# A change to a kernel

A Trainium2 kernel in raw Bass for eight cores. Each change is traced through the code before it is run; then its result is given, and at the end why.

## The inputs

From the reference program:

~~~python
kernel_name = 'mk_recurrent_d2_jaxref_r8_1193d6'
~~~

The reference program's inputs, by name, type and shape, before any split over the cores:

~~~text
L0_attn_x: float32 [2, 1024, 128]
L0_attn_wq: float32 [128, 128]
L0_attn_wk: float32 [128, 128]
L0_attn_wv: float32 [128, 128]
L0_attn_wo: float32 [128, 128]
L0_ffn_w_gate: float32 [352, 128]
L0_ffn_w_up: float32 [352, 128]
L0_ffn_w_down: float32 [128, 352]
L1_attn_w_qkvb: float32 [3088, 128]
L1_attn_w_o: float32 [128, 1024]
L1_attn_ln_g: float32 [128]
L1_attn_ln_b: float32 [128]
L1_ffn_Wr: float32 [128, 4]
L1_ffn_br: float32 [4]
L1_ffn_W1: float32 [4, 128, 512]
L1_ffn_b1: float32 [4, 512]
L1_ffn_W2: float32 [4, 512, 128]
L1_ffn_b2: float32 [4, 128]
~~~

## The kernel

This version passes the check below. Parts that the changes do not touch are left out, as marked.

~~~python
import concourse.bass as bass
from concourse import mybir
from contextlib import ExitStack
CORES = 8
P = 128
SEQS, SEQ, D = 2, 1024, 128
BLOCKS = SEQ // P
HALF = SEQ // 2
HB = BLOCKS // 2
CHUNKS = 4
CHUNK_TILES = [[(i, t) for i in (2 * n, 2 * n + 1) for t in range(SEQS)] for n in range(CHUNKS)]
DVE_TILES = (2, 0, 0, 0)
HEADS, DH = 16, 64
HD = HEADS * DH
FF0 = 352
BLK = 16
EXPERTS, FF1, TOPK = 4, 512, 2
FT = FF1 // P
NF = EXPERTS * FT
SMALL = HEADS + EXPERTS
NB = 3 * HD + SMALL
EPS = 1e-5
SCALE0 = float(D) ** -0.5
SCALE1 = float(DH) ** -0.5
def recurrent_d2_kernel(nc, x, w_attn0, w_gate_up, w_down, rope, w_qkvb, w_o, rows, w1, b1, w2, b2, out):
# ... lines 26 to 28 left out
    X_AX = mybir.AxisListType.X
    STEP = 2.0 ** 22 - 4.0
    ctx = ExitStack()
    with ctx:
# ... lines 33 to 44 left out
        ROPE = XN_ROPE[:, 2 * SEQ:4 * SEQ].rearrange("p (m s) -> p m s", m=2)
        KC, KS = KCS[:, 0, :, :], KCS[:, 1, :, :]
        PR, PT = PRT[:, 0, :, :], PRT[:, 1, :, :]
        WA = sb("WA", [P, 6, D])
        WVO = sb("WVO", [P, D])
        WGU_ALL = sb("WGU", [P, 2 * 3 * D])
        WGU = WGU_ALL[:, :].rearrange("p (n c k) -> p n c k", n=2, c=3)
        WD = sb("WD", [P, FF0])
        WGUT = sb("WGUT", [P, 2, FF0])
        WDT = sb("WDT", [P, 3, D])
        WB = sb("WB", [P, NB])
# ... lines 56 to 63 left out
        lower = sb("lower", [P, EXPERTS, EXPERTS])
# ... lines 65 to 71 left out
        QP = sb("QP", [P, 2, 2, SEQS, P])
        QR = sb("QR", [P, 2, SEQS, P])
# ... lines 74 to 78 left out
        q_x = quant_buffers("q_x", SEQS * D)
        q_w = quant_buffers("q_w", 2 * 3 * D)
        q_d = quant_buffers("q_d", FF0)
        q_h = quant_buffers("q_h", 2 * FF0)
        smax = sb("smax", [P, SEQS, 2])
        nmax = sb("nmax", [P, SEQS])
        rsum = sb("rsum", [P, SEQS, 2])
        rall = sb("rall", [P, SEQS])
        rinv = sb("rinv", [P, SEQS])
        AT = sb("AT", [P, SEQS, P])
        tg = sb("tg", [P, SEQS, FF0])
        sg = sb("sg", [P, SEQS, FF0])
# ... lines 91 to 100 left out
        tb = sb("tb", [P, SEQS, HEADS])
        sig = sb("sig", [P, SEQS, HEADS])
        nlg = sb("nlg", [P, SEQS, EXPERTS])
        nlmax = sb("nlmax", [P, SEQS])
        lexp = sb("lexp", [P, SEQS, EXPERTS])
        gt = sb("gt", [P, SEQS, EXPERTS, EXPERTS])
        eq = sb("eq", [P, SEQS, EXPERTS, EXPERTS])
        rank = sb("rank", [P, SEQS, EXPERTS])
        wsel = sb("wsel", [P, SEQS, EXPERTS])
        wsum = sb("wsum", [P, SEQS])
        gw = sb("gw", [P, SEQS, EXPERTS])
# ... lines 112 to 115 left out
        rs = sb("rs", [P, 4, HEADS])
        rr = sb("rr", [P, 4, HEADS])
        dots = sb("dots", [P, 4, HEADS])
        nd = sb("nd", [P, 4, HEADS])
        zz = sb("zz", [P, 3, HEADS])
        rz = sb("rz", [P, 3, HEADS])
        cc = sb("cc", [P, 10, HEADS])
        OX = sb("OX", [P, HD])
        OV = WB[:, 0:2 * HD].rearrange("p (t c) -> p t c", t=SEQS)
        OT = XNT
        hT = sb("hT", [P, 8, SEQS * P])
        mo = sb("mo", [P, 2, SEQS, D])
        tm = sb("tm", [P, SEQS, D])
        gm = sb("gm", [P, SEQS, D])
# ... lines 130 to 138 left out
        HH = pb("HH", [P, 1024])
        YY = pb("YY", [P, 1024])
        XT_SLOTS = (R0[:, 0:512], R0[:, 512:1024], R1[:, 0:512], R1[:, 512:1024])
        K_SLOTS = (HH[:, 512:1024], YY[:, 0:512], R0[:, 0:512], R0[:, 512:1024])
        S_SLOTS = (R1, HH)
        HQ_SLOTS = (YY[:, 512:1024], R0[:, 512:1024])
        GU_SLOTS = (YY, R0)
        QK_SLOTS = (R1, R0, HH, R1)
        V_SLOTS = (YY, R0)
        DOWN = (YY[:, 0:D], HH[:, 512:512 + D])
# ... lines 149 to 154 left out
        x_in = [sem(f"x_in{n}") for n in range(CHUNKS)]
        wgu_in, wd_in, wa_in = sem("wgu_in"), sem("wd_in"), sem("wa_in")
# ... lines 157 to 159 left out
        ident_zeroed, const_ready = sem("ident_zeroed"), sem("const_ready")
# ... lines 161 to 164 left out
        wvo_done, wvo_ready = sem("wvo_done"), sem("wvo_ready")
        q_done, q_prod, qr_ready = sem("q_done"), sem("q_prod"), sem("qr_ready")
        k_done, kc_ready, ks_ready = sem("k_done"), sem("kc_ready"), sem("ks_ready")
        xq_ready, xqT_done, xqT_copied = sem("xq_ready"), sem("xqT_done"), sem("xqT_copied")
        x_scaled, x_sized, w_scaled, w_sized = sem("x_scaled"), sem("x_sized"), sem("w_scaled"), sem("w_sized")
        h_scaled, h_sized = sem("h_scaled"), sem("h_sized")
        d_scaled, d_sized = sem("d_scaled"), sem("d_sized")
        x_rounded, w_inverse, w_rounded = sem("x_rounded"), sem("w_inverse"), sem("w_rounded")
# ... lines 173 to 175 left out
        scores_done, nmax_ready, p_ready = sem("scores_done"), sem("nmax_ready"), sem("p_ready")
        pT_done, pT_copied = sem("pT_done"), sem("pT_copied")
        at_done, at_copied, s_done = sem("at_done"), sem("at_copied"), sem("s_done")
        gu_done, gate_tanh, h_read, hq_ready = sem("gu_done"), sem("gate_tanh"), sem("h_read"), sem("hq_ready")
# ... lines 180 to 182 left out
        small_done, beta_tanh, logits_read = sem("small_done"), sem("beta_tanh"), sem("logits_read")
        logits_ready, lexp_ready, gates_ready = sem("logits_ready"), sem("lexp_ready"), sem("gates_ready")
        qk_done, qk_relu, qk_exp, feat_ready = sem("qk_done"), sem("qk_relu"), sem("qk_exp"), sem("feat_ready")
        prod_ready = sem("prod_ready")
        v_done = sem("v_done")
        o0_ready, v1_read, o1_ready = sem("o0_ready"), sem("v1_read"), sem("o1_ready")
        oT_done, oT_copied, wo_done = sem("oT_done"), sem("oT_copied"), sem("wo_done")
        mlp1_done, hT_ready, mlp2_done = sem("mlp1_done"), sem("hT_ready"), sem("mlp2_done")
# ... lines 191 to 220 left out
        def _(pool):
# ... lines 222 to 231 left out
            def chunk_rstd(n):
                cols = slice(4 * n, 4 * n + 4)
                pool.wait_ge(var_ready, n + 1)
# ... lines 235 to 251 stand in the diff
            by_block(q_d, 3, WD[:, :], FF0 // BLK).then_inc(d_scaled, 1)
            pool.wait_ge(d_rounded, 1)
            by_block(q_d, 1, WD[:, :], FF0 // BLK).then_inc(wd_quant, 1)
            for t in range(SEQS):
                pool.wait_ge(var1_ready, t + 1)
                gp.tensor_tensor(rstd1[:, t:t + 1], ve1[:, t:t + 1], minus_half[:, 0:1], ALU.pow).then_inc(rstd1_ready, 1)
            def product(n, f0, f1):
# ... lines 259 to 267 stand in the diff
            for t in range(SEQS):
                rstd_out(t)
        @block.scalar
        def _(act):
            sc = nc.scalar
            for n in (1, 3):
                act.dma_start(X[:, 2 * n:2 * n + 2, :, :], x[:, 2 * n:2 * n + 2, :, :]).then_inc(x_in[n], 16)
            act.dma_start(WA[:, :, :], w_attn0).then_inc(wa_in, 16)
# ... lines 276 to 284 stand in the diff
            def copy_xnT(n):
                act.wait_ge(xnT_done, n + 1)
                sc.activation(XNT[:, :, 2 * n:2 * n + 2, :], XT_SLOTS[n].rearrange("p (t i k) -> p t i k", t=SEQS, i=2),
                              ACT.Copy).then_inc(xnT_ready, 1)
            def size(q, src, b0, width):
                return sc.activation(q[4][:, b0:b0 + width], src, ACT.Abs, scale=STEP)
            def size_weights():
                act.wait_ge(w_scaled, 1)
                size(q_w, WGU_ALL[:, :], 0, 2 * 3 * D).then_inc(w_sized, 1)
            def size_w_down():
                act.wait_ge(d_scaled, 1)
                size(q_d, WD[:, :], 0, FF0).then_inc(d_sized, 1)
# ... lines 297 to 317 stand in the diff
            size_w_down()
            copy_wguT(0, 0)
            copy_wguT(1, 1)
            def gate(t):
                act.wait_ge(gu_done, t + 1)
                sc.activation(tg[:, t, :], GU_SLOTS[t][:, 0:FF0], ACT.Tanh, scale=0.5).then_inc(gate_tanh, 1)
            def exp_scores(t, h):
                act.wait_ge(nmax_ready, t + 1)
                sc.activation(PR[:, t, h * HALF:h * HALF + HALF], S_SLOTS[t][:, h * 512:h * 512 + 512], ACT.Exp,
                              bias=nmax[:, t:t + 1], scale=SCALE0, accum_out=rsum[:, t, h:h + 1]).then_inc(p_ready, 1)
            def copy_pT(t):
                act.wait_ge(pT_done, 2 * t + 1)
                sc.activation(PT[:, t, 0:HALF], S_SLOTS[t][:, 0:512], ACT.Copy).then_inc(pT_copied, 1)
# ... lines 331 to 333 left out
            def copy_pT1(t):
                act.wait_ge(pT_done, 2 * t + 2)
                sc.activation(PT[:, t, HALF:SEQ], S_SLOTS[t][:, 512:1024], ACT.Copy).then_inc(pT_copied, 1)
            def copy_hidden(t):
                act.wait_ge(hqT_done, t + 1)
                sc.activation(hqT[:, 0:2, t, :], HQ_SLOTS[t][:, 0:2 * P].rearrange("p (c k) -> p c k", c=2), ACT.Copy).then_inc(hqT_copied, 1)
                sc.activation(hqT[0:96, 2, t, :], HQ_SLOTS[t][0:96, 2 * P:3 * P], ACT.Copy).then_inc(hqT_copied, 1)
            def tanh_down(t):
                act.wait_ge(down_done, t + 1)
                sc.activation(td[:, t, :], DOWN[t], ACT.Tanh, scale=0.5).then_inc(down_tanh, 1)
            def copy_x1T(t):
                act.wait_ge(x1T_done, t + 1)
                sc.activation(x1T[:, t, :], X1T_SLOTS[t], ACT.Copy).then_inc(x1T_ready, 1)
# ... lines 347 to 371 stand in the diff
            def exp(n):
# ... lines 373 to 381 stand in the diff
            act.wait_ge(small_done, 1)
            sc.activation(tb[:, :, :], SM[:, :, 0:HEADS], ACT.Tanh, scale=0.5).then_inc(beta_tanh, 1)
# ... lines 384 to 389 left out
            def copy_oT(t, half):
                act.wait_ge(oT_done, 2 * t + half + 1)
                sc.activation(OT[:, t, 4 * half:4 * half + 4, :].rearrange("p c k -> p (c k)"),
                              OT_SLOTS[t][:, half * 512:half * 512 + 512], ACT.Copy).then_inc(oT_copied, 1)
            for f in range(NF):
                act.wait_ge(mlp1_done, f + 1)
                if f >= 8:
                    act.wait_ge(mlp2_done, f // FT - 1)
                sc.activation(hT[:, f % 8, :], H[f], ACT.Gelu, bias=B1[:, f:f + 1]).then_inc(hT_ready, 1)
            act.wait_ge(gwT_done, 1)
# ... lines 400 to 410 stand in the diff
            steps = [0]
            def mark(ins):
                steps[0] += 1
                ins.then_inc(dve_step, 1)
                return steps[0]
            def need(step):
                dve.wait_ge(dve_step, step)
            def link(ins):
                need(mark(ins))
            def blocks(ap):
                return ap.rearrange("p (n k) -> p n k", k=BLK)
            def one_statistic(col):
                return v.bn_stats(st[:, col, :], X[:, col // 2, col % 2, :])
            def statistics(n):
                dve.wait_ge(x_in[n], 16)
                for col in range(4 * n, 4 * n + 4):
                    last = one_statistic(col)
                return mark(last)
            def moments(n, step):
# ... lines 430 to 436 stand in the diff
                cols = slice(4 * n, 4 * n + 4)
                v.scalar_tensor_tensor(nmr[:, cols], mv[:, cols, 0], -1.0, rstd[:, cols], ALU.mult, ALU.mult).then_inc(nmr_ready, 1)
                for i, t in CHUNK_TILES[n][:DVE_TILES[n]]:
                    col = 2 * i + t
                    v.tensor_scalar(XN[:, i, t, :], X[:, i, t, :], mv[:, col, 0:1], rstd[:, col:col + 1],
                                    ALU.subtract, ALU.mult).then_inc(xn_dve, 1)
            def block_max(q, src, b):
                return v.tensor_reduce(q[0][:, b], blocks(src), axis=X_AX, op=ALU.max, apply_absolute_value=True)
            def block_scale(q, b):
                return v.tensor_scalar(q[1][:, b], q[0][:, b], 1.0 / 6.0, 1e-12, ALU.mult, ALU.max)
            def block_inverse(q, b):
                return v.reciprocal(q[3][:, b], q[1][:, b])
            def times(q, part, dst, src, b):
                n = b.stop - b.start
# ... lines 451 to 495 stand in the diff
                dve.wait_ge(k_done, n + 1)
                dve.wait_ge(rope_in[n // 2], 16)
                return v.tensor_tensor(dst[:, :, chunk(n)], by_seq(K_SLOTS[n]),
                                       ROPE[:, table, chunk(n)].unsqueeze(1).broadcast_to([P, SEQS, 2 * P]), ALU.mult)
            def cosine(n):
# ... lines 501 to 529 stand in the diff
                return mark(v.tensor_reduce(smax[:, t, h:h + 1], S_SLOTS[t][:, h * 512:h * 512 + 512], axis=X_AX, op=ALU.max))
            def row_max(t, step):
                need(step)
                v.tensor_scalar(nmax[:, t:t + 1], smax[:, t, 0:1], smax[:, t, 1:2], -SCALE0, ALU.max, ALU.mult).then_inc(nmax_ready, 1)
# ... lines 534 to 541 stand in the diff
            def times_up(t):
                v.tensor_tensor(sg[:, t, :], sg[:, t, :], GU_SLOTS[t][:, 512:512 + FF0], ALU.mult).then_inc(h_read, 1)
            nb = FF0 // BLK
            b, e = [slice(t * nb, t * nb + nb) for t in range(SEQS)], [slice(t * FF0, t * FF0 + FF0) for t in range(SEQS)]
            def half_scales(t):
                ins = v.tensor_scalar(q_h[2][:, b[t]], q_h[0][:, b[t]], 1.0 / 6.0, 2e-12, ALU.mult, ALU.max)
                step = mark(ins)
                v.tensor_scalar(q_h[1][:, b[t]], q_h[0][:, b[t]], 0.5 / 6.0, 1e-12, ALU.mult, ALU.max)
# ... lines 550 to 589 stand in the diff
            def attention_gated(t):
# ... lines 591 to 594 left out
            def variance(t):
# ... lines 596 to 598 left out
                v.tensor_scalar(ve1[:, t:t + 1], mv1[:, t, 1:2], EPS, None, ALU.add).then_inc(var1_ready, 1)
            def normalise1(t):
# ... lines 601 to 621 stand in the diff
            residual(1)
            variance(1)
            normalise1(1)
            def features(n):
                dve.wait_ge(qk_exp, n + 1)
                v.scalar_tensor_tensor(F[:, n, :], QK_SLOTS[n][:, :], 0.0, EX[:, n, :], ALU.max, ALU.add).then_inc(feat_ready, 1)
            def sum_features(n):
                dve.wait_ge(feat_ready, n + 1)
                return mark(v.tensor_reduce(fs[:, n, :], by_head(F[:, n, :]), axis=X_AX, op=ALU.add))
            def dot(n, k):
                dve.wait_ge(prod_ready, k)
                return mark(v.tensor_reduce(dots[:, n, :], by_head(PD[:, n, :]), axis=X_AX, op=ALU.add))
# ... lines 634 to 641 stand in the diff
            dve.wait_ge(beta_tanh, 1)
# ... lines 643 to 720 stand in the diff
            def weigh_expert(ex):
                for t in range(SEQS):
                    y = Y[ex][:, t * D:(t + 1) * D]
                    ins = v.scalar_tensor_tensor(mo[:, ex % 2, t, :], y, gw[:, t, ex:ex + 1], mo[:, (ex + 1) % 2, t, :],
# ... lines 725 to 734 left out
            def attended(t):
                dve.wait_ge(wo_done, t + 1)
                return mark(v.tensor_tensor(y1[:, t, :], WO_SLOTS[t], x1n[:, t, :], ALU.add))
            def statistic2(t):
                return mark(v.bn_stats(st2[:, t, :], y1[:, t, :]))
            def moments2(t):
                return mark(v.bn_aggr(mv2[:, t, :], st2[:, t, :]))
            def variance2(t):
                v.tensor_scalar(ve2[:, t:t + 1], mv2[:, t, 1:2], EPS, None, ALU.add).then_inc(var2_ready, 1)
            def centred(t):
                return mark(v.scalar_tensor_tensor(yn[:, t, :], y1[:, t, :], mv2[:, t, 0:1], gscale[:, t, :], ALU.subtract, ALU.mult))
            def result(t):
# ... lines 747 to 761 stand in the diff
            ky = attended(1)
            need(ky)
            ky = statistic2(1)
# ... lines 765 to 773 left out
        def _(pe):
# ... lines 775 to 779 left out
            def transpose_xn(n):
                for tile in range(4):
# ... lines 782 to 787 left out
                    last = tr(XT_SLOTS[n][:, (2 * t + i) * P:(2 * t + i + 1) * P], XN[:, 2 * n + i, t, :], ident[:, :])
                last.then_inc(xnT_done, 1)
            def keys(n):
                pe.wait_ge(xnT_ready, n + 1)
# ... lines 792 to 822 stand in the diff
                    w = min(P, FF0 - c * P)
                    last = tr(YY[:, n * 512 + c * P:n * 512 + c * P + w], WGU[0:w, n, c, :], ident[0:w, 0:w])
                last.then_inc(wguT_done, 1)
            def gate_up(t):
                for n in range(2):
# ... lines 828 to 842 stand in the diff
                for i in range(HB):
# ... lines 844 to 855 stand in the diff
            def transpose_hidden(t):
                pe.wait_ge(hq_ready, t + 1)
                for n in range(3):
                    w = min(P, FF0 - n * P)
                    last = tr(HQ_SLOTS[t][0:w, n * P:(n + 1) * P], sg[:, t, n * P:n * P + w], ident[:, :])
# ... lines 861 to 867 left out
            def transpose_x1n(t):
                pe.wait_ge(x1n_ready, t + 1)
                tr(X1T_SLOTS[t], x1n[:, t, :], ident[:, :]).then_inc(x1T_done, 1)
            def transpose_w_down():
                pe.wait_ge(wd_quant, 1)
                pe.wait_ge(h_read, 1)
                for c in range(3):
                    w = min(P, FF0 - c * P)
                    last = tr(YY[0:w, (c + 1) * D:(c + 2) * D], WD[:, c * P:c * P + w], ident[:, :])
# ... lines 877 to 911 stand in the diff
            pe.wait_ge(feat_ready, 2)
# ... lines 913 to 918 stand in the diff
# ... lines 919 to 934 left out
            def moe(f0, f1):
                for f in range(f0, f1):
                    if f < NF:
# ... lines 938 to 980 stand in the diff
# ... lines 981 to 1003 left out
    for core in range(CORES):
# ... lines 1005 to 1015 left out
~~~

## The check

Each version is built for the chip and then run in the instruction-level simulator with its race detector on. The run must end, and the outputs must be finite and agree with the reference within bounds. A version can fail by a data race, a semaphore race, a deadlock, NaN or inf, wrong values, a read of memory that it has not written, or a refusal by the build. The simulator fills memory that was never written with NaN and refuses most reads of bytes that still belong to an earlier tile.

## Change 1, to the kernel above

~~~diff
--- before.py
+++ after.py
@@ -235,17 +235,17 @@
                 gp.tensor_tensor(rstd[:, cols], ve[:, cols], minus_half[:, :], ALU.pow).then_inc(rstd_ready, 1)
             for n in range(CHUNKS):
                 chunk_rstd(n)
-            pool.wait_ge(q_prod, 1)
-            gp.tensor_tensor(QR[:, 0, :, :], QP[:, 0, 0, :, :], QP[:, 0, 1, :, :], ALU.add).then_inc(qr_ready, 1)
-            pool.wait_ge(q_prod, 3)
-            gp.tensor_tensor(QR[:, 1, :, :], QP[:, 1, 0, :, :], QP[:, 1, 1, :, :], ALU.subtract).then_inc(qr_ready, 1)
             def by_block(q, part, a, n):
                 return gp.tensor_tensor(a.rearrange("p (n k) -> p n k", k=BLK), a.rearrange("p (n k) -> p n k", k=BLK),
                                         q[part][:, 0:n].unsqueeze(2).broadcast_to([P, n, BLK]), ALU.mult)
             pool.wait_ge(x_rounded, 1)
             by_block(q_x, 1, xq[:, :], SEQS * D // BLK).then_inc(xq_ready, 1)
+            pool.wait_ge(q_prod, 1)
+            gp.tensor_tensor(QR[:, 0, :, :], QP[:, 0, 0, :, :], QP[:, 0, 1, :, :], ALU.add).then_inc(qr_ready, 1)
             pool.wait_ge(w_inverse, 1)
             by_block(q_w, 3, WGU_ALL[:, :], 2 * 3 * D // BLK).then_inc(w_scaled, 1)
+            pool.wait_ge(q_prod, 3)
+            gp.tensor_tensor(QR[:, 1, :, :], QP[:, 1, 0, :, :], QP[:, 1, 1, :, :], ALU.subtract).then_inc(qr_ready, 1)
             pool.wait_ge(w_rounded, 1)
             by_block(q_w, 1, WGU_ALL[:, :], 2 * 3 * D // BLK).then_inc(wgu_quant, 1)
             pool.wait_ge(d_inverse, 1)
@@ -259,9 +259,9 @@
                 pool.wait_ge(feat_ready, max(f0, f1) + 1)
                 gp.tensor_tensor(PD[:, n, :], F[:, f0, :], F[:, f1, :], ALU.mult).then_inc(prod_ready, 1)
             product(0, 0, 1)
+            product(2, 2, 3)
             product(1, 1, 2)
             product(3, 1, 3)
-            product(2, 2, 3)
             def rstd_out(t):
                 pool.wait_ge(var2_ready, t + 1)
                 gp.tensor_tensor(rstd2[:, t:t + 1], ve2[:, t:t + 1], minus_half[:, 0:1], ALU.pow).then_inc(rstd2_ready, 1)
@@ -276,9 +276,9 @@
             act.dma_start(ROPE[:, :, HALF:SEQ], rope[:, :, HALF:SEQ]).then_inc(rope_in[1], 16)
             act.wait_ge(const_ready, 1)
             sc.activation(table[:, :], minus_half[:, 0:1], ACT.Exp)
-            def normalise(n):
+            def normalise(n, first, last):
                 act.wait_ge(nmr_ready, n + 1)
-                for i, t in CHUNK_TILES[n][DVE_TILES[n]:]:
+                for i, t in CHUNK_TILES[n][first:last]:
                     col = 2 * i + t
                     sc.activation(XN[:, i, t, :], X[:, i, t, :], ACT.Identity, bias=nmr[:, col:col + 1],
                                   scale=rstd[:, col:col + 1]).then_inc(xn_act, 1)
@@ -297,21 +297,22 @@
             def size_hidden(t):
                 act.wait_ge(h_scaled, t + 1)
                 size(q_h, sg[:, t, :], t * FF0, FF0).then_inc(h_sized, 1)
-            normalise(0)
+            normalise(0, DVE_TILES[0], 4)
             copy_xnT(0)
-            normalise(1)
+            normalise(1, 0, 1)
             act.wait_ge(x_scaled, 1)
             size(q_x, xq[:, :], 0, SEQS * D).then_inc(x_sized, 1)
-            copy_xnT(1)
-            normalise(2)
-            copy_xnT(2)
-            normalise(3)
-            copy_xnT(3)
+            normalise(1, 1, 4)
             act.wait_ge(wvo_done, 1)
             sc.activation(WVO[:, :], YY[:, 896:1024], ACT.Copy).then_inc(wvo_ready, 1)
-            size_weights()
+            normalise(2, 0, 4)
+            copy_xnT(1)
+            copy_xnT(2)
+            normalise(3, 0, 4)
             act.wait_ge(xqT_done, 1)
             sc.activation(xqT[:, :, :].rearrange("p t k -> p (t k)"), YY[:, 512:768], ACT.Copy).then_inc(xqT_copied, 1)
+            copy_xnT(3)
+            size_weights()
             def copy_wguT(k, n):
                 act.wait_ge(wguT_done, k + 1)
                 sc.activation(WGUT[:, n, :], YY[:, n * 512:n * 512 + FF0], ACT.Copy).then_inc(wguT_copied, 1)
@@ -347,25 +348,25 @@
             gate(0)
             exp_scores(0, 0)
             exp_scores(0, 1)
+            gate(1)
+            exp_scores(1, 0)
             size_hidden(0)
-            gate(1)
+            exp_scores(1, 1)
             copy_pT(0)
             copy_pT1(0)
             act.wait_ge(wdT_done, 1)
             sc.activation(WDT[:, 0:2, :].rearrange("p c d -> p (c d)"), YY[:, D:3 * D], ACT.Copy).then_inc(wdT_copied, 1)
             sc.activation(WDT[0:96, 2, :], YY[0:96, 3 * D:4 * D], ACT.Copy).then_inc(wdT_copied, 1)
-            exp_scores(1, 0)
-            exp_scores(1, 1)
+            copy_pT(1)
+            size_hidden(1)
             copy_hidden(0)
             copy_at(0)
-            size_hidden(1)
+            copy_pT1(1)
             tanh_down(0)
-            copy_pT(1)
-            copy_pT1(1)
+            copy_hidden(1)
             copy_at(1)
+            tanh_down(1)
             copy_x1T(0)
-            copy_hidden(1)
-            tanh_down(1)
             def relu(n):
                 act.wait_ge(qk_done, n + 1)
                 sc.activation(EX[:, n, :], QK_SLOTS[n][:, :], ACT.Relu, scale=-1.0).then_inc(qk_relu, 1)
@@ -373,9 +374,9 @@
                 act.wait_ge(qk_relu, n + 1)
                 sc.activation(EX[:, n, :], EX[:, n, :], ACT.Exp, scale=-1.0).then_inc(qk_exp, 1)
             relu(0)
+            copy_x1T(1)
             exp(0)
             relu(1)
-            copy_x1T(1)
             exp(1)
             relu(2)
             exp(2)
@@ -400,11 +401,12 @@
             sc.activation(gwT[:, :, :], by_seq(HH[0:EXPERTS, 0:256]), ACT.Copy).then_inc(gwT_copied, 1)
             act.wait_ge(bias_done, 1)
             sc.activation(mo[:, 1, :, :], by_seq(HH[:, 512:768]), ACT.Copy).then_inc(bias_copied, 1)
-            for t in range(SEQS):
-                for half in range(2):
-                    copy_oT(t, half)
+            copy_oT(0, 0)
+            copy_oT(0, 1)
+            copy_oT(1, 0)
             act.wait_ge(moe_summed, 1)
             sc.activation(tm[:, :, :], mo[:, 1, :, :], ACT.Tanh).then_inc(moe_tanh, 1)
+            copy_oT(1, 1)
         @block.vector
         def _(dve):
             v = nc.vector
@@ -430,7 +432,9 @@
                 need(step)
                 for col in range(4 * n, 4 * n + 4):
                     last = v.bn_aggr(mv[:, col, :], st[:, col, :])
-                link(last)
+                return mark(last)
+            def spread(n, step):
+                need(step)
                 v.tensor_scalar(ve[:, 4 * n:4 * n + 4], mv[:, 4 * n:4 * n + 4, 1], EPS, None, ALU.add).then_inc(var_ready, 1)
             def normalise(n):
                 dve.wait_ge(rstd_ready, n + 1)
@@ -451,45 +455,53 @@
                 return v.tensor_tensor(blocks(dst), blocks(src), q[part][:, b].unsqueeze(2).broadcast_to([P, n, BLK]), ALU.mult)
             def rounded(q, a, e):
                 return v.scalar_tensor_tensor(a, q[4][:, e], 1.5 * STEP, a, ALU.max, ALU.subtract)
-            moments(0, statistics(0))
-            moments(1, statistics(1))
+            spread(0, moments(0, statistics(0)))
+            k = moments(1, statistics(1))
             normalise(0)
+            spread(1, k)
             own, a = XN[:, 0, :, :].rearrange("p t d -> p (t d)"), xq[:, :]
             b, e = slice(0, SEQS * D // BLK), slice(0, SEQS * D)
+            wgu, bw, ew = WGU_ALL[:, :], slice(0, 2 * 3 * D // BLK), slice(0, 2 * 3 * D)
+            wd, bd, ed = WD[:, :], slice(0, FF0 // BLK), slice(0, FF0)
             dve.wait_ge(xn_dve, 2)
             k = mark(block_max(q_x, own, b))
             dve.wait_ge(x_in[2], 16)
             one_statistic(8)
             need(k)
             k = mark(block_scale(q_x, b))
+            one_statistic(9)
+            need(k)
+            k = mark(block_inverse(q_x, b))
+            one_statistic(10)
             normalise(1)
             need(k)
-            k = mark(block_inverse(q_x, b))
-            one_statistic(9)
-            one_statistic(10)
-            s2 = mark(one_statistic(11))
-            need(k)
             times(q_x, 3, a, own, b).then_inc(x_scaled, 1)
-            moments(2, s2)
-            dve.wait_ge(x_in[3], 16)
-            for col in (12, 13, 14):
-                one_statistic(col)
-            s3 = mark(one_statistic(15))
-            normalise(2)
-            moments(3, s3)
+            s2 = moments(2, mark(one_statistic(11)))
+            spread(2, s2)
             dve.wait_ge(x_sized, 1)
             k = mark(rounded(q_x, a, e))
+            s3 = moments(3, statistics(3))
+            normalise(2)
+            spread(3, s3)
+            need(k)
+            rounded(q_x, a, e).then_inc(x_rounded, 1)
+            dve.wait_ge(wgu_in, 16)
+            kw = mark(block_max(q_w, wgu, bw))
             dve.wait_ge(q_done, 1)
             dve.wait_ge(rope_in[0], 16)
             Q = HH[:, 0:512].rearrange("p (m t k) -> p m t k", m=2, t=SEQS)
+            def swapped(m):
+                v.tensor_tensor(QP[:, 1, m, :, :], Q[:, m, :, :], ROPE[:, 1 - m, 0:P].unsqueeze(1).broadcast_to([P, SEQS, P]),
+                                ALU.mult).then_inc(q_prod, 1)
             v.tensor_tensor(QP[:, 0, :, :, :], Q, ROPE[:, :, 0:P].unsqueeze(2).broadcast_to([P, 2, SEQS, P]),
                             ALU.mult).then_inc(q_prod, 1)
-            for m in range(2):
-                v.tensor_tensor(QP[:, 1, m, :, :], Q[:, m, :, :], ROPE[:, 1 - m, 0:P].unsqueeze(1).broadcast_to([P, SEQS, P]),
-                                ALU.mult).then_inc(q_prod, 1)
             normalise(3)
-            need(k)
-            rounded(q_x, a, e).then_inc(x_rounded, 1)
+            need(kw)
+            kw = mark(block_scale(q_w, bw))
+            swapped(0)
+            need(kw)
+            block_inverse(q_w, bw).then_inc(w_inverse, 1)
+            swapped(1)
             def chunk(n):
                 return slice(2 * n * P, 2 * n * P + 2 * P)
             def roped(n, table, dst):
@@ -501,29 +513,23 @@
                 roped(n, 0, KC).then_inc(kc_ready, 1)
             def sine(n):
                 roped(n, 1, KS).then_inc(ks_ready, 1)
-            wgu, bw, ew = WGU_ALL[:, :], slice(0, 2 * 3 * D // BLK), slice(0, 2 * 3 * D)
-            wd, bd, ed = WD[:, :], slice(0, FF0 // BLK), slice(0, FF0)
-            dve.wait_ge(wgu_in, 16)
-            need(mark(block_max(q_w, wgu, bw)))
-            need(mark(block_scale(q_w, bw)))
-            block_inverse(q_w, bw).then_inc(w_inverse, 1)
             cosine(0)
-            sine(0)
-            cosine(1)
-            sine(1)
             dve.wait_ge(wd_in, 16)
             kd = mark(block_max(q_d, wd, bd))
+            cosine(1)
+            sine(0)
+            sine(1)
             dve.wait_ge(w_sized, 1)
             kw = mark(rounded(q_w, wgu, ew))
             need(kd)
             kd = mark(block_scale(q_d, bd))
             need(kw)
             rounded(q_w, wgu, ew).then_inc(w_rounded, 1)
+            cosine(2)
+            cosine(3)
             need(kd)
             block_inverse(q_d, bd).then_inc(d_inverse, 1)
-            cosine(2)
             sine(2)
-            cosine(3)
             sine(3)
             def half_max(t, h):
                 dve.wait_ge(scores_done, ((1, 3), (2, 4))[t][h])
@@ -534,8 +540,11 @@
             half_max(0, 0)
             half_max(1, 0)
             dve.wait_ge(d_sized, 1)
-            need(mark(rounded(q_d, wd, ed)))
+            kd = mark(rounded(q_d, wd, ed))
+            km = half_max(0, 1)
+            need(kd)
             rounded(q_d, wd, ed).then_inc(d_rounded, 1)
+            row_max(0, km)
             def silu(t):
                 dve.wait_ge(gate_tanh, t + 1)
                 return mark(v.scalar_tensor_tensor(sg[:, t, :], tg[:, t, :], 1.0, GU_SLOTS[t][:, 0:FF0], ALU.add, ALU.mult))
@@ -550,40 +559,46 @@
                 return step
             def half_inverse(t):
                 return v.reciprocal(q_h[3][:, b[t]], q_h[2][:, b[t]])
-            ks = silu(0)
-            km = half_max(0, 1)
+            need(silu(0))
+            times_up(0)
+            dve.wait_ge(h_read, 1)
+            need(mark(block_max(q_h, sg[:, 0, :], b[0])))
+            k0 = half_scales(0)
+            km = half_max(1, 1)
+            need(k0)
+            k0 = mark(half_inverse(0))
+            row_max(1, km)
+            need(k0)
+            times(q_h, 3, sg[:, 0, :], sg[:, 0, :], b[0]).then_inc(h_scaled, 1)
+            ks = silu(1)
+            dve.wait_ge(p_ready, 2)
+            kr = mark(v.tensor_tensor(rall[:, 0:1], rsum[:, 0, 0:1], rsum[:, 0, 1:2], ALU.add))
             need(ks)
-            times_up(0)
-            row_max(0, km)
-            dve.wait_ge(h_read, 1)
-            link(block_max(q_h, sg[:, 0, :], b[0]))
-            k0 = half_scales(0)
-            need(k0)
-            link(half_inverse(0))
-            times(q_h, 3, sg[:, 0, :], sg[:, 0, :], b[0]).then_inc(h_scaled, 1)
+            times_up(1)
             dve.wait_ge(h_sized, 1)
             k0 = mark(rounded(q_h, sg[:, 0, :], e[0]))
-            km = half_max(1, 1)
+            dve.wait_ge(h_read, 2)
+            k1 = mark(block_max(q_h, sg[:, 1, :], b[1]))
             need(k0)
             k0 = mark(rounded(q_h, sg[:, 0, :], e[0]))
-            row_max(1, km)
+            need(k1)
+            k1 = half_scales(1)
+            need(k1)
+            k1 = mark(half_inverse(1))
             need(k0)
             times(q_h, 1, sg[:, 0, :], sg[:, 0, :], b[0]).then_inc(hq_ready, 1)
-            need(silu(1))
-            times_up(1)
-            dve.wait_ge(h_read, 2)
-            link(block_max(q_h, sg[:, 1, :], b[1]))
-            k1 = half_scales(1)
-            dve.wait_ge(p_ready, 2)
-            kr = mark(v.tensor_tensor(rall[:, 0:1], rsum[:, 0, 0:1], rsum[:, 0, 1:2], ALU.add))
-            need(k1)
-            k1 = mark(half_inverse(1))
-            need(kr)
-            kr = mark(v.reciprocal(rinv[:, 0:1], rall[:, 0:1]))
             need(k1)
             times(q_h, 3, sg[:, 1, :], sg[:, 1, :], b[1]).then_inc(h_scaled, 1)
+            need(kr)
+            k0 = mark(v.reciprocal(rinv[:, 0:1], rall[:, 0:1]))
+            dve.wait_ge(p_ready, 4)
+            kr = mark(v.tensor_tensor(rall[:, 1:2], rsum[:, 1, 0:1], rsum[:, 1, 1:2], ALU.add))
+            need(kr)
+            kr = mark(v.reciprocal(rinv[:, 1:2], rall[:, 1:2]))
             dve.wait_ge(h_sized, 2)
-            k1 = mark(rounded(q_h, sg[:, 1, :], e[1]))
+            need(mark(rounded(q_h, sg[:, 1, :], e[1])))
+            need(mark(rounded(q_h, sg[:, 1, :], e[1])))
+            times(q_h, 1, sg[:, 1, :], sg[:, 1, :], b[1]).then_inc(hq_ready, 1)
             def ffn_gated(t):
                 dve.wait_ge(down_tanh, t + 1)
                 return mark(v.scalar_tensor_tensor(g0[:, t, :], td[:, t, :], 1.0, DOWN[t], ALU.add, ALU.mult))
@@ -601,21 +616,12 @@
                 dve.wait_ge(rstd1_ready, t + 1)
                 v.tensor_scalar(x1n[:, t, :], x1[:, t, :], mv1[:, t, 0:1], rstd1[:, t:t + 1], ALU.subtract,
                                 ALU.mult).then_inc(x1n_ready, 1)
-            k0 = ffn_gated(0)
+            need(ffn_gated(0))
             need(k0)
-            need(kr)
             need(attention_gated(0))
             residual(0)
             variance(0)
-            dve.wait_ge(p_ready, 4)
-            kr = mark(v.tensor_tensor(rall[:, 1:2], rsum[:, 1, 0:1], rsum[:, 1, 1:2], ALU.add))
-            need(k1)
-            k1 = mark(rounded(q_h, sg[:, 1, :], e[1]))
             normalise1(0)
-            need(kr)
-            kr = mark(v.reciprocal(rinv[:, 1:2], rall[:, 1:2]))
-            need(k1)
-            times(q_h, 1, sg[:, 1, :], sg[:, 1, :], b[1]).then_inc(hq_ready, 1)
             need(ffn_gated(1))
             need(kr)
             need(attention_gated(1))
@@ -634,8 +640,10 @@
             def weigh(dst, values, coef):
                 return v.tensor_tensor(by_head(dst), by_head(values),
                                        cc[:, coef, :].unsqueeze(2).broadcast_to([P, HEADS, DH]), ALU.mult)
+            full = [P, SEQS, EXPERTS, EXPERTS]
+            other = nlg[:, :, :].unsqueeze(2).broadcast_to(full)
+            theirs = nlg[:, :, :].unsqueeze(3).broadcast_to(full)
             features(0)
-            s0 = sum_features(0)
             features(1)
             s1 = sum_features(1)
             dve.wait_ge(small_done, 1)
@@ -643,78 +651,77 @@
             dve.wait_ge(rows_in, 16)
             v.scalar_tensor_tensor(nlg[:, :, :], SM[:, :, HEADS:SMALL], -1.0, ROWS[:, 2 * D:].unsqueeze(1).broadcast_to([P, SEQS, EXPERTS]),
                                    ALU.mult, ALU.subtract).then_inc(logits_read, 1)
+            features(2)
             dve.wait_ge(logits_read, 1)
             v.tensor_reduce(nlmax[:, :], nlg[:, :, :], axis=X_AX, op=ALU.min).then_inc(logits_ready, 1)
-            features(2)
-            full = [P, SEQS, EXPERTS, EXPERTS]
-            other = nlg[:, :, :].unsqueeze(2).broadcast_to(full)
-            theirs = nlg[:, :, :].unsqueeze(3).broadcast_to(full)
+            dve.wait_ge(const_ready, 6)
+            k = mark(v.tensor_tensor(eq[:, :, :, :], other, theirs, ALU.is_equal))
+            v.tensor_tensor(gt[:, :, :, :], other, theirs, ALU.is_lt)
+            kb = mark(v.tensor_scalar(sig[:, :, :], tb[:, :, :], 0.5, 0.5, ALU.mult, ALU.add))
+            need(k)
+            k = mark(v.tensor_tensor(eq[:, :, :, :], eq[:, :, :, :], lower[:, :, :].unsqueeze(1).broadcast_to(full), ALU.mult))
             features(3)
+            need(k)
+            k = mark(v.tensor_tensor(gt[:, :, :, :], gt[:, :, :, :], eq[:, :, :, :], ALU.add))
             s2 = sum_features(2)
+            need(k)
+            kq = mark(v.tensor_reduce(rank[:, :, :], gt[:, :, :, :], axis=X_AX, op=ALU.add))
             s3 = sum_features(3)
-            need(s3)
+            s0 = sum_features(0)
+            d0 = dot(0, 1)
+            need(s0)
             ks = mark(v.reciprocal(rs[:, :, :], fs[:, :, :]))
-            d0 = dot(0, 1)
-            d1 = dot(1, 2)
-            d3 = dot(3, 3)
+            d2 = dot(2, 2)
+            d1 = dot(1, 3)
             need(ks)
             v.tensor_tensor(rr[:, 1:3, :], rs[:, 1:3, :], rs[:, 2:4, :], ALU.mult)
             v.tensor_tensor(rr[:, 0, :], rs[:, 0, :], rs[:, 1, :], ALU.mult)
-            ks = mark(v.tensor_tensor(rr[:, 3, :], rs[:, 1, :], rs[:, 3, :], ALU.mult))
-            dve.wait_ge(beta_tanh, 1)
-            kb = mark(v.tensor_scalar(sig[:, :, :], tb[:, :, :], 0.5, 0.5, ALU.mult, ALU.add))
-            d2 = dot(2, 4)
-            dve.wait_ge(const_ready, 6)
-            v.tensor_tensor(gt[:, :, :, :], other, theirs, ALU.is_lt)
-            k = mark(v.tensor_tensor(eq[:, :, :, :], other, theirs, ALU.is_equal))
-            need(d2)
+            v.tensor_tensor(rr[:, 3, :], rs[:, 1, :], rs[:, 3, :], ALU.mult)
+            d3 = dot(3, 4)
+            need(kq)
+            dve.wait_ge(lexp_ready, 2)
+            k = mark(v.scalar_tensor_tensor(wsel[:, :, :], rank[:, :, :], float(TOPK), lexp[:, :, :], ALU.is_lt, ALU.mult))
+            need(d3)
             kn = mark(v.tensor_tensor(nd[:, :, :], dots[:, :, :], rr[:, :, :], ALU.mult))
             need(k)
-            k = mark(v.tensor_tensor(eq[:, :, :, :], eq[:, :, :, :], lower[:, :, :].unsqueeze(1).broadcast_to(full), ALU.mult))
+            k = mark(v.tensor_reduce(wsum[:, :], wsel[:, :, :], axis=X_AX, op=ALU.add))
             need(kn)
-            v.tensor_scalar(zz[:, 0, :], nd[:, 0, :], EPS, None, ALU.add)
+            v.scalar_tensor_tensor(zz[:, 2, :], nd[:, 1, :], EPS, nd[:, 2, :], ALU.add, ALU.add)
             v.tensor_scalar(zz[:, 1, :], nd[:, 3, :], EPS, None, ALU.add)
-            kz = mark(v.scalar_tensor_tensor(zz[:, 2, :], nd[:, 1, :], EPS, nd[:, 2, :], ALU.add, ALU.add))
+            kz = mark(v.tensor_scalar(zz[:, 0, :], nd[:, 0, :], EPS, None, ALU.add))
             need(k)
-            k = mark(v.tensor_tensor(gt[:, :, :, :], gt[:, :, :, :], eq[:, :, :, :], ALU.add))
+            k = mark(v.reciprocal(wsum[:, :], wsum[:, :]))
+            need(kb)
+            k4 = mark(v.tensor_tensor(cc[:, 4, :], sig[:, 1, :], nd[:, 2, :], ALU.mult))
             need(kz)
             kz = mark(v.reciprocal(rz[:, :, :], zz[:, :, :]))
             need(k)
-            k = mark(v.tensor_reduce(rank[:, :, :], gt[:, :, :, :], axis=X_AX, op=ALU.add))
-            k4 = mark(v.tensor_tensor(cc[:, 4, :], sig[:, 1, :], nd[:, 2, :], ALU.mult))
+            v.scalar_tensor_tensor(gw[:, :, :], wsel[:, :, :], 0.5, wsum[:, :].unsqueeze(2).broadcast_to([P, SEQS, EXPERTS]),
+                                   ALU.mult, ALU.mult).then_inc(gates_ready, 1)
             need(kz)
+            k3 = mark(v.tensor_tensor(cc[:, 3, :], nd[:, 3, :], rz[:, 1, :], ALU.mult))
             k9 = mark(v.scalar_tensor_tensor(cc[:, 9, :], sig[:, 0, :], SCALE1 / (1 + EPS), rz[:, 0, :], ALU.mult, ALU.mult))
-            k3 = mark(v.tensor_tensor(cc[:, 3, :], nd[:, 3, :], rz[:, 1, :], ALU.mult))
             k8 = mark(v.scalar_tensor_tensor(cc[:, 8, :], sig[:, 0, :], SCALE1 / (1 + EPS), rz[:, 2, :], ALU.mult, ALU.mult))
+            need(k3)
+            k5 = mark(v.tensor_tensor(cc[:, 5, :], cc[:, 4, :], cc[:, 3, :], ALU.mult))
             need(k9)
             k0 = mark(v.tensor_tensor(cc[:, 0, :], cc[:, 9, :], nd[:, 0, :], ALU.mult))
-            need(k3)
-            k5 = mark(v.tensor_tensor(cc[:, 5, :], cc[:, 4, :], cc[:, 3, :], ALU.mult))
+            need(k5)
+            k6 = mark(v.tensor_tensor(cc[:, 6, :], cc[:, 5, :], cc[:, 3, :], ALU.mult))
+            k1 = mark(v.scalar_tensor_tensor(cc[:, 1, :], cc[:, 5, :], SCALE1, rz[:, 2, :], ALU.mult, ALU.mult))
+            need(k6)
+            k7 = mark(v.tensor_tensor(cc[:, 7, :], nd[:, 1, :], cc[:, 6, :], ALU.subtract))
             need(k0)
             dve.wait_ge(v_done, 1)
             weigh(OV[:, 0, :], V_SLOTS[0][:, :], 0).then_inc(o0_ready, 1)
-            dve.wait_ge(lexp_ready, 2)
-            k = mark(v.scalar_tensor_tensor(wsel[:, :, :], rank[:, :, :], float(TOPK), lexp[:, :, :], ALU.is_lt, ALU.mult))
-            need(k5)
-            k1 = mark(v.scalar_tensor_tensor(cc[:, 1, :], cc[:, 5, :], SCALE1, rz[:, 2, :], ALU.mult, ALU.mult))
-            k6 = mark(v.tensor_tensor(cc[:, 6, :], cc[:, 5, :], cc[:, 3, :], ALU.mult))
-            need(k)
-            k = mark(v.tensor_reduce(wsum[:, :], wsel[:, :, :], axis=X_AX, op=ALU.add))
-            need(k6)
-            k7 = mark(v.tensor_tensor(cc[:, 7, :], nd[:, 1, :], cc[:, 6, :], ALU.subtract))
-            need(k)
-            k = mark(v.reciprocal(wsum[:, :], wsum[:, :]))
             need(k7)
             k2 = mark(v.tensor_tensor(cc[:, 2, :], cc[:, 7, :], cc[:, 8, :], ALU.mult))
-            need(k)
-            v.scalar_tensor_tensor(gw[:, :, :], wsel[:, :, :], 0.5, wsum[:, :].unsqueeze(2).broadcast_to([P, SEQS, EXPERTS]),
-                                   ALU.mult, ALU.mult).then_inc(gates_ready, 1)
+            dve.wait_ge(v_done, 2)
+            weigh(OV[:, 1, :], V_SLOTS[1][:, :], 1).then_inc(v1_read, 1)
             need(k2)
             k = mark(weigh(OX[:, :], V_SLOTS[0][:, :], 2))
-            dve.wait_ge(v_done, 2)
-            weigh(OV[:, 1, :], V_SLOTS[1][:, :], 1).then_inc(v1_read, 1)
+            dve.wait_ge(v1_read, 1)
             need(k)
-            dve.wait_ge(v1_read, 1)
             for half in range(2):
                 cols = slice(half * 512, half * 512 + 512)
                 v.tensor_tensor(OV[:, 1, cols], OV[:, 1, cols], OX[:, cols], ALU.add).then_inc(o1_ready, 1)
@@ -747,15 +754,18 @@
                 dve.wait_ge(rstd2_ready, t + 1)
                 v.scalar_tensor_tensor(OUT[:, t, :], yn[:, t, :], rstd2[:, t:t + 1], gbias[:, t, :], ALU.mult, ALU.add).then_inc(out_ready, 1)
             dve.wait_ge(moe_tanh, 1)
-            link(v.scalar_tensor_tensor(gm[:, :, :], tm[:, :, :], 1.0, mo[:, 1, :, :], ALU.add, ALU.mult))
+            kg = mark(v.scalar_tensor_tensor(gm[:, :, :], tm[:, :, :], 1.0, mo[:, 1, :, :], ALU.add, ALU.mult))
+            ky = attended(0)
+            need(kg)
             kg = mark(v.tensor_tensor(gscale[:, :, :], gm[:, :, :], ROWS[:, 0:D].unsqueeze(1).broadcast_to([P, SEQS, D]), ALU.mult))
+            need(ky)
+            ky = statistic2(0)
             kb = mark(v.tensor_tensor(gbias[:, :, :], gm[:, :, :], ROWS[:, D:2 * D].unsqueeze(1).broadcast_to([P, SEQS, D]), ALU.mult))
-            ky = attended(0)
+            need(ky)
+            ky = moments2(0)
             need(kb)
             kb = mark(v.tensor_tensor(gbias[:, :, :], gbias[:, :, :], x1[:, :, :], ALU.add))
             need(ky)
-            need(statistic2(0))
-            need(moments2(0))
             variance2(0)
             need(kg)
             kc = centred(0)
@@ -792,31 +802,31 @@
                 mm(K_SLOTS[n], WA[:, 2, :], XNT[:, :, 2 * n:2 * n + 2, :], start=True, stop=True).then_inc(k_done, 1)
             transpose_xn(0)
             pe.wait_ge(wa_in, 16)
+            mm(YY[:, 896:1024], WA[:, 4, :], WA[:, 5, :], start=True, stop=True).then_inc(wvo_done, 1)
             pe.wait_ge(xnT_ready, 1)
             for m in range(2):
                 last = mm(HH[:, m * 256:m * 256 + 256], WA[:, m, :], XNT[:, :, 0, :], start=True, stop=True)
             last.then_inc(q_done, 1)
             transpose_xn(1)
+            transpose_xn(2)
             keys(0)
-            mm(YY[:, 896:1024], WA[:, 4, :], WA[:, 5, :], start=True, stop=True).then_inc(wvo_done, 1)
-            transpose_xn(2)
             keys(1)
             transpose_xn(3)
-            keys(2)
-            keys(3)
             def transpose_xq():
                 pe.wait_ge(wvo_ready, 1)
                 pe.wait_ge(xq_ready, 1)
                 for t in range(SEQS):
                     last = tr(YY[:, 512 + t * P:512 + (t + 1) * P], xq[:, t * P:(t + 1) * P], ident[:, :])
                 last.then_inc(xqT_done, 1)
-            def scores(h, t):
+            def scores_cosine(h, t):
+                pe.wait_ge(qr_ready, 1)
+                pe.wait_ge(kc_ready, 2 * h + 2)
+                mm(S_SLOTS[t][:, h * 512:h * 512 + 512], QR[:, 0, t, :], KC[:, t, h * HALF:h * HALF + HALF], start=True, stop=False)
+            def scores_sine(h, t):
                 pe.wait_ge(qr_ready, 2)
-                pe.wait_ge(kc_ready, 2 * h + 2)
                 pe.wait_ge(ks_ready, 2 * h + 2)
-                cols = slice(h * HALF, h * HALF + HALF)
-                mm(S_SLOTS[t][:, h * 512:h * 512 + 512], QR[:, 0, t, :], KC[:, t, cols], start=True, stop=False)
-                mm(S_SLOTS[t][:, h * 512:h * 512 + 512], QR[:, 1, t, :], KS[:, t, cols], start=False, stop=True).then_inc(scores_done, 1)
+                mm(S_SLOTS[t][:, h * 512:h * 512 + 512], QR[:, 1, t, :], KS[:, t, h * HALF:h * HALF + HALF],
+                   start=False, stop=True).then_inc(scores_done, 1)
             def transpose_gate_up(n):
                 pe.wait_ge(wgu_quant, 1)
                 for c in range(3):
@@ -828,15 +838,21 @@
                     last = mm(GU_SLOTS[t][:, n * 512:n * 512 + FF0], xqT[:, t, :], WGUT[:, n, :], start=True, stop=True)
                 last.then_inc(gu_done, 1)
             transpose_xq()
-            scores(0, 0)
-            scores(0, 1)
+            keys(2)
+            scores_cosine(0, 0)
+            keys(3)
+            scores_cosine(0, 1)
+            scores_sine(0, 0)
+            scores_sine(0, 1)
+            scores_cosine(1, 0)
             pe.wait_ge(xqT_copied, 1)
             transpose_gate_up(0)
             transpose_gate_up(1)
+            scores_sine(1, 0)
             pe.wait_ge(wguT_copied, 2)
             gate_up(0)
-            scores(1, 0)
-            scores(1, 1)
+            scores_cosine(1, 1)
+            scores_sine(1, 1)
             gate_up(1)
             def transpose_p(t, h):
                 pe.wait_ge(p_ready, 2 * t + h + 1)
@@ -844,12 +860,13 @@
                     last = tr(S_SLOTS[t][:, h * 512 + i * P:h * 512 + (i + 1) * P],
                               PR[:, t, h * HALF + i * P:h * HALF + (i + 1) * P], ident[:, :])
                 last.then_inc(pT_done, 1)
-            def attend(t):
-                for i in range(BLOCKS):
+            def attend(t, i0, i1):
+                for i in range(i0, i1):
                     if i % HB == 0:
                         pe.wait_ge(pT_copied, 2 * t + i // HB + 1)
                     last = mm(S_SLOTS[t][:, 0:P], XN[:, i, t, :], PT[:, t, i * P:(i + 1) * P], start=i == 0, stop=i == BLOCKS - 1)
-                last.then_inc(at_done, 1)
+                if i1 == BLOCKS:
+                    last.then_inc(at_done, 1)
             def attention_out(t):
                 pe.wait_ge(at_copied, t + 1)
                 mm(S_SLOTS[t][:, P:2 * P], AT[:, t, :], WVO[:, :], start=True, stop=True).then_inc(s_done, 1)
@@ -877,35 +894,36 @@
                 last.then_inc(wdT_done, 1)
             def project(t, col, R, m):
                 return mm(R[:, m * 512:m * 512 + 512], x1T[:, t, :], WB[:, col + m * 512:col + m * 512 + 512], start=True, stop=True)
+            transpose_w_down()
             transpose_p(0, 0)
             transpose_p(0, 1)
-            transpose_w_down()
-            attend(0)
+            transpose_p(1, 0)
+            transpose_p(1, 1)
+            attend(0, 0, 6)
             transpose_hidden(0)
-            attention_out(0)
+            attend(0, 6, BLOCKS)
             pe.wait_ge(wdT_copied, 2)
             down(0)
-            transpose_p(1, 0)
-            transpose_p(1, 1)
-            attend(1)
+            attention_out(0)
+            attend(1, 0, 4)
+            transpose_hidden(1)
+            attend(1, 4, BLOCKS)
+            down(1)
+            attention_out(1)
             transpose_x1n(0)
-            attention_out(1)
-            transpose_hidden(1)
             pe.wait_ge(wb_in, 16)
             pe.wait_ge(x1T_ready, 1)
             project(0, 0, QK_SLOTS[0], 0)
-            down(1)
             project(0, 0, QK_SLOTS[0], 1).then_inc(qk_done, 1)
             project(0, HD, QK_SLOTS[1], 0)
+            transpose_x1n(1)
             project(0, HD, QK_SLOTS[1], 1).then_inc(qk_done, 1)
             def values(t, half):
                 return project(t, 2 * HD, V_SLOTS[t], half)
-            values(0, 0)
-            transpose_x1n(1)
-            values(0, 1).then_inc(v_done, 1)
             pe.wait_ge(x1T_ready, 2)
             project(1, 0, QK_SLOTS[2], 0)
             project(1, 0, QK_SLOTS[2], 1).then_inc(qk_done, 1)
+            values(0, 0)
             pe.wait_ge(feat_ready, 1)
             project(1, HD, QK_SLOTS[3], 0)
             project(1, HD, QK_SLOTS[3], 1).then_inc(qk_done, 1)
@@ -913,6 +931,7 @@
             for t in range(SEQS):
                 last = mm(SM[:, t, :], x1T[:, t, :], WB[:, 3 * HD:], start=True, stop=True)
             last.then_inc(small_done, 1)
+            values(0, 1).then_inc(v_done, 1)
             values(1, 0)
             pe.wait_ge(logits_read, 1)
             values(1, 1).then_inc(v_done, 1)
@@ -938,43 +957,46 @@
                         mlp1(f)
                     if f > FT:
                         mlp2((f - FT - 1) // FT, (f - FT - 1) % FT)
-            def transpose_heads(t):
-                for n in range(HD // P):
-                    if t == 0:
-                        pe.wait_ge(o0_ready, 1)
-                    else:
-                        pe.wait_ge(o1_ready, n // 4 + 1)
+            def transpose_heads(t, half):
+                pe.wait_ge((o0_ready, o1_ready)[t], (1, half + 1)[t])
+                for n in range(4 * half, 4 * half + 4):
                     last = tr(OT_SLOTS[t][:, n * P:(n + 1) * P], OV[:, t, n * P:(n + 1) * P], ident[:, :])
-                    if n % 4 == 3:
-                        last.then_inc(oT_done, 1)
-            def heads_out(t):
-                pe.wait_ge(oT_copied, 2 * t + 2)
-                for n in range(HD // P):
+                last.then_inc(oT_done, 1)
+            def heads_out(t, half):
+                pe.wait_ge(oT_copied, 2 * t + half + 1)
+                for n in range(4 * half, 4 * half + 4):
                     last = mm(WO_SLOTS[t], OT[:, t, n, :], WO[:, n, :], start=n == 0, stop=n == HD // P - 1)
-                last.then_inc(wo_done, 1)
+                if half == 1:
+                    last.then_inc(wo_done, 1)
             pe.wait_ge(w1_in, 16)
             moe(0, FT + 1)
             pe.wait_ge(w2_in, 16)
             moe(FT + 1, NF)
+            moe(NF, NF + 1)
             pe.wait_ge(gates_ready, 1)
             pe.wait_ge(hT_ready, NF - 1)
             for t in range(SEQS):
                 last = tr(HH[0:EXPERTS, t * P:(t + 1) * P], gw[:, t, :], ident[:, :])
             last.then_inc(gwT_done, 1)
-            moe(NF, NF + 1)
+            moe(NF + 1, NF + 3)
             pe.wait_ge(gwT_copied, 1)
+            pe.wait_ge(hT_ready, NF)
             pe.wait_ge(b2_in, 16)
             for t in range(SEQS):
                 last = mm(HH[:, 512 + t * D:512 + (t + 1) * D], gwT[:, t, :], B2[:, :], start=True, stop=True)
             last.then_inc(bias_done, 1)
-            moe(NF + 1, NF + FT + 1)
+            transpose_heads(0, 0)
+            moe(NF + 3, NF + 5)
             pe.wait_ge(bias_copied, 1)
-            transpose_heads(0)
-            transpose_heads(1)
+            transpose_heads(0, 1)
             pe.wait_ge(wo_in, 16)
             pe.wait_ge(v1_read, 1)
-            heads_out(0)
-            heads_out(1)
+            heads_out(0, 0)
+            transpose_heads(1, 0)
+            heads_out(0, 1)
+            transpose_heads(1, 1)
+            heads_out(1, 0)
+            heads_out(1, 1)
 def kernel(**inputs):
     import numpy as np
     import concourse.bacc as bacc
~~~

### Trace

1. The diff, in order.
- Pool: the two `QR` instructions move behind `xq_ready` and `w_scaled`; `product(2,2,3)` becomes second.
- ACT front: `normalise` takes a tile range; `copy_xnT`, WVO, `xqT`, `size_weights` are reordered.
- ACT middle: `exp_scores`, `size_hidden`, `copy_pT`, `copy_hidden`, `tanh_down`, `copy_x1T` are reordered.
- ACT tail: `copy_oT(1,1)` goes behind the MoE tanh.
- DVE front: `moments` splits off `spread`; quantisation of w, d interleaves with `QP` and RoPE.
- DVE middle and tail: hidden quantisation, softmax sums, router and coefficient chain, final norm are reordered.
- PE: WVO earlier; `scores` split into cosine and sine; `attend`, `transpose_heads`, `heads_out` split; MoE tail reordered.

2. Front statistics. `spread(0, moments(0, statistics(0)))` waits for the step of the last `bn_aggr`, then raises `var_ready` to 1. `k = moments(1, ...)`, `normalise(0)`, `spread(1, k)` gives 2, `spread(2, s2)` 3, `spread(3, s3)` 4. `normalise(1)` needs `rstd_ready` 2, after `spread(1)`; `normalise(2)` needs 3, after `spread(2)`; `normalise(3)` needs 4, after `spread(3)`. Pool's four `chunk_rstd` need only these. Columns 8 to 11 are all issued before `moments(2)`. No cycle.

3. x quantisation. The step of `block_inverse` is needed before `times(q_x, 3, ...)`. ACT tiles: `normalise(0, 2, 4)` does two, `normalise(1, 0, 1)` plus `(1, 1, 4)` does four, in the same `xn_act` order. `size(q_x...)` waits `x_scaled`; DVE waits `x_sized` before `rounded`, and `need(k)` separates the two roundings. Each read meets a completed write.

4. Can the early `QR[:,0]` free Q's bank too soon? Q is `HH[:, 0:512]`; `scores_cosine(0, 1)` writes that bank with only `qr_ready` 1, while `swapped(0)` and `swapped(1)` also read Q. It also has `pe.wait_ge(kc_ready, 2 * h + 2)`, here 2. `cosine(1)` raises that and stands behind both `swapped` calls on DVE, whose queue the Trainium skill gives as strict FIFO. The increment on `cosine(1)` therefore comes behind the swapped reads.

5. `q_prod`: the first product gives 1, `swapped(0)` 2, `swapped(1)` 3. Pool waits 1, then `w_inverse`, then 3; DVE raises `w_inverse` between the two swaps without waiting on Pool. It cannot lock.

6. PSUM in the score phase. `keys(2)` writes R0a (XT slot 0) and waits `xnT_ready` 3; `keys(3)` writes R0b and waits 4. `scores_cosine(0,0)` writes R1a, XT slot 2, already copied by `xnT_ready` 3. `scores_cosine(1,0)` writes R1b, slot 3, behind `keys(3)`. `scores_cosine(1,1)` writes HHb, K slot 0, behind `scores_sine(1,0)` with `ks_ready` 4. Groups left open between cosine and sine are alone in their bank: the keys go to R0, the gate transposes to YY, and the Trainium skill limits a `first_mm` clear to its own bank. `scores_done` counts (h,t) = (0,0),(0,1),(1,0),(1,1), which fits `((1, 3), (2, 4))[t][h]`.

7. Does ACT's `xqT_done` wait ahead of `copy_xnT(3)` deadlock? PE issues `transpose_xn(3)`, then `transpose_xq`, needing `wvo_ready` and `xq_ready`. WVO is copied earlier on ACT, and `x_rounded` precedes DVE's `q_done` wait. `keys(3)` comes later. `w_sized` follows `copy_xnT(3)`; DVE reaches it after `sine(1)`, which needs only `keys(1)`. `d_inverse` follows `cosine(3)`, and PE reaches `keys(3)` after `kc_ready` 2. It runs through.

8. Hidden path. PE's `transpose_w_down` writes YYa after `h_read` 1; that increment follows `silu(0)` by `need`, and gate(0) precedes silu. DVE `half_max(1,1)` needs `scores_done` 4, issued after `gate_up(0)`, no dependence on `h_scaled`. ACT `exp_scores(1,0)` needs `nmax_ready` 2 from `row_max(1, km)`, ahead of `h_scaled` 1. DVE then needs `p_ready` 2, `h_sized` 1, `p_ready` 4, `h_sized` 2; ACT gives them in that order, with `copy_pT(0)`, `copy_pT1(0)`, the WDT copies and `copy_pT(1)` between, fed by PE without `hq_ready`.

9. PE: `attend(0,0,6)` waits `pT_copied` 1 and 2; `transpose_hidden(0)` goes to YYb, leaving R1a's group intact; `down(0)` writes YYa after `wdT_copied` 2. `attend(1,0,4)` waits 3 and `attend(1,4,8)` waits 4, so `down(1)` into HHb follows the copy of HHb. `copy_pT1(1)` sits behind `copy_at(0)`, whose `at_done` 1 is already issued. DVE's `k0` is now the step of `rinv[0]` and `kr` that of `rinv[1]`; both attention products have their `need`.

10. `X1T_SLOTS` is defined in omitted lines, so its bank cannot be fixed. `transpose_x1n(1)` waits `x1n_ready` 2, after DVE has consumed both down results, and project into HH waits `x1T_ready` 2. `transpose_x1n(0)` now follows `down(1)`; overlap with `HH[:, 512:640]` would matter, but no printed line shows one.

11. Projections. `values(0,0)` and `values(0,1)` write YYa and YYb after x1T work; `v_done` still counts t=0 first. ACT puts `copy_x1T(1)` before `exp(0)`; PE issues that transpose before its `feat_ready` 1 wait. DVE's removed second `beta_tanh` wait is covered by the kept `dve.wait_ge(beta_tanh, 1)` ahead of `sig`.

12. Products: order 0, 2, 1, 3 on Pool against `dot(0,1)`, `dot(2,2)`, `dot(1,3)`, `dot(3,4)`. `sum_features(0)` is last and `need(s0)` covers all four sums. `rr` is unmarked, but `need(d3)` is a later step.

13. Coefficients: `gt` precedes the marked `eq` multiply, which `need(k)` covers. `cc4` needs `kb`; `cc3`, `cc9`, `cc8` need `kz`; `cc5` needs `k3` (later than `k4`); `cc6`, `cc1` need `k5`; `cc7` needs `k6`; `cc0` needs `k9`. `need(k7)` covers `k1` for the second `weigh` and `k8` for `cc2`. `wsum` and `gw` each have their `need`.

14. MoE tail: f=16 runs `mlp2(2,3)`; f=17 and 18 now run `mlp2(3,0)`, `mlp2(3,1)` before the bias. Would that wait on `weigh_expert(0)`, which reads `mo[:, 1]` from `bias_copied`? The waits in `mlp2` are omitted; nothing printed shows one. The bias matmul gains `hT_ready` NF. `transpose_heads(0,1)` still follows `bias_copied`; the first half precedes it, in an omitted slot.

15. Heads: `oT_copied` is awaited at 1, 2, 3, 4 in ACT's order. `copy_oT(1,1)` follows `moe_summed`, fed by MoE work PE issued earlier. Final norm: `need(kg)`, `need(ky)`, `need(kb)` precede each dependent read.

16. No fault found. The riskiest new access is `scores_cosine(0,1)` over Q's bank, closed by its `kc_ready` wait of 2. Remaining doubt lies in omitted slots. A pass is forecast.

Verdict before the run: it passes the check (chance of passing: 80 in 100).

### Result

The version passed the check. It also gave the right result on a Trainium2 chip.

## Why change 1 passed

A near version failed with a data race:

~~~text
PsumBankConflict: PSUM bank conflict (core 0): PE WRITE(HH) and the earlier Activation READ(HH) both use PSUM bank 4, partitions 0-31, and nothing orders them: the earlier instruction is Activation instruction #80 and engine PE is only synchronized with Activation instructions through #79.
Prior Instruction I-272 : ACT Activation wait:S[mlp2_done]>=2 out=[dt.float32@hT_set+1536:[[2048, 128], [1, 256]]] in=[dt.float32@HH_set:[[1024, 128], [1, 256]], dt.float32@B1_set+14:[[16, 128], [1, 1]], 1, 0] func=ActivationFunctionType.Gelu  update:S[hT_ready]++1
[cut]
~~~

From that version to this one:

~~~diff
--- before.py
+++ after.py
@@ -975,4 +975,5 @@
             moe(NF, NF + 1)
             pe.wait_ge(gates_ready, 1)
+            pe.wait_ge(hT_ready, NF - 1)
             for t in range(SEQS):
                 last = tr(HH[0:EXPERTS, t * P:(t + 1) * P], gw[:, t, :], ident[:, :])
@@ -980,4 +981,5 @@
             moe(NF + 1, NF + 3)
             pe.wait_ge(gwT_copied, 1)
+            pe.wait_ge(hT_ready, NF)
             pe.wait_ge(b2_in, 16)
             for t in range(SEQS):
~~~

The near version broke in the reordered MoE tail. The gate transposes `last = tr(HH[0:EXPERTS, t * P:(t + 1) * P], gw[:, t, :], ident[:, :])` write columns 0 to 255 of `HH` on PE. In the near version an earlier Activation instruction still reads those columns. Its operands show which: bias at `B1_set+14`, output at `hT_set+1536`, and 1536 is 6 × 256, so it is the Gelu of f = 14 (slot 14 % 8 = 6). The PE instruction is not named, but the code narrows it down. ACT raises `gwT_copied` behind all its Gelus, so only PE work in front of `pe.wait_ge(gwT_copied, 1)` can race with f = 14, and of the printed writes between the first added wait and that one only the gate transposes go to the bank of columns 0 to 511. The second added wait, in front of the bias matmul, stands behind `gwT_copied` and is not the one that removes this race.

`pe.wait_ge(gates_ready, 1)` orders PE behind the router on DVE, not behind ACT's Gelu. The message says that PE was synchronized only through Activation #79, while the read is #80. `pe.wait_ge(hT_ready, NF - 1)` waits for 15 increments, f = 0 to 14, so it includes that read. The message states the rule, and the Trainium skill agrees: different engines on one bank and quadrant must be ordered.

The wait also stands in the kernel before the change. The change moves `moe(NF, NF + 1)` in front of it and keeps it before the transposes. Nothing printed makes it block: its producers are issued earlier, `mlp1` up to f = 15 and, for the `mlp2_done` 2 that the Gelu of f = 14 waits for, `mlp2` through expert 1, all by the end of `moe(FT + 1, NF)`.

The trace in hindsight. The forecast was right. The place that broke the near version was not tested, though: step 14 looks at the MoE tail but treats only `mo[:, 1]`, the bias matmul and `transpose_heads`, and never sets the gate transposes in `HH` columns 0 to 255 against the Gelu of f = 14. Step 16 names `scores_cosine(0,1)` as the riskiest access; its closing by `kc_ready` 2 in step 4 is sound. So the pass was reached without closing the hazard that the near run shows. Step 10 rested on the omitted `X1T_SLOTS`, and step 14 on omitted `mlp2` waits and `OT_SLOTS`. The passing run leaves no failure at those three places under the check. The chip gave the right result.

To carry over. When PE work around a PSUM slot is reordered, find the last reader of that bank on each other engine and check that a wait before the new write covers that very instruction; a wait on another engine's result, here `gates_ready`, did not cover it.
